# A change to a kernel

A Trainium2 kernel in raw Bass for eight cores. Each change is traced through the code before it is run; then its result is given, and at the end why.

## The inputs

The reference program's inputs, by name, type and shape, before any split over the cores:

~~~text
L0_attn_x: float32 [2, 4096, 4096]
L0_attn_Wq: float32 [4096, 4096]
L0_attn_Wk: float32 [128, 4096]
L0_attn_Wv: float32 [128, 4096]
L0_attn_Wo: float32 [4096, 4096]
L0_ffn_base_W: float32 [4096, 4096]
L0_ffn_router_W: float32 [8, 4096]
L0_ffn_lora_A: float32 [8, 4096, 16]
L0_ffn_lora_B: float32 [8, 16, 4096]
~~~

## The kernel

This version passes the check below. Parts that the changes do not touch are left out, as marked.

~~~python
import contextlib
import numpy as np
import concourse.bass as bass
import concourse.mybir as mybir
from concourse.bass_utils import run_bass_kernel_spmd
F32 = mybir.dt.float32
BF16 = mybir.dt.bfloat16
AF = mybir.ActivationFunctionType
ALU = mybir.AluOpType
D = 4096
DH = 128
H = 32
TOWN = 1024
TEXT = 1536
NT = 8
NTX = 12
OC = 512
NSLAB = D // OC
EPS = 1e-5
SCALE = 1.0 / float(np.sqrt(DH))
NCORES = 8
XO = [2, 3, 4, 5, 6, 7, 8, 9, 0, 1, 10, 11]
NQF = 4
UNITS = ([(h, 0) for h in range(NQF)] + [(h, 1) for h in range(NQF)]
         + [(h, f) for h in range(NQF, H) for f in range(2)])
UNIT_AT = {u: n for n, u in enumerate(UNITS)}
NSTEP = 64
GAPS = [5, 5, 3, 5, 4, 2, 4, 3]
LAST_FILL = -(-(len(UNITS) - 2 * NQF) * 32 // sum(GAPS))
GAPS_END = [2, 2, 1, 1, 1, 1, 1, 1]
D_EARLY = 30
BK = [6, 7, 0, 1, 2, 3, 4, 5]
def _rope_cache(S=4096, Dh=DH, base=10000.0):
    inv_freq = 1.0 / base ** (np.arange(0, Dh, 2, dtype=np.float32) / Dh)
    t = np.arange(S, dtype=np.float32)
    f = np.outer(t, inv_freq)
    cos = np.zeros((S, Dh), dtype=np.float32)
    sin = np.zeros((S, Dh), dtype=np.float32)
    cos[:, 0::2] = np.cos(f); cos[:, 1::2] = np.cos(f)
    sin[:, 0::2] = np.sin(f); sin[:, 1::2] = np.sin(f)
    return cos, sin
def _rope_places():
    out = [([], [], []) for _ in range(NSTEP)]
    done, u = 0, 2 * NQF
    for i in range(LAST_FILL):
        for k, n in enumerate(GAPS):
            done += n
            while u < len(UNITS) and done >= 32 * (u - 2 * NQF + 1):
                out[i][0 if k < 2 else 1 if k < 7 else 2].append(u)
                u += 1
    assert u == len(UNITS)
    return out
def build_program():
    nc = bass.Bass("TRN2", target_bir_lowering=False)
    def din(name, shape, dt=F32):
        return nc.dram_tensor(name, list(shape), dt, kind="ExternalInput").ap()
# ... lines 57 to 60 left out
    wo_p = din("wo_p", (32 * 128, D))
    base_p = din("base_p", (32 * 128, D))
    ra_p = din("ra_p", (128, 32 * 136))
    b_all = din("b_all", (128, D))
    cos_o = din("cos_o", (128, TOWN))
    sin_o = din("sin_o", (128, TOWN))
    cos_h = din("cos_h", (128, 512))
    sin_h = din("sin_h", (128, 512))
    kbias = din("kbias", (128, 24))
    alphas = din("alphas", (128, 16))
    identity = din("identity", (128, 128))
    out_hbm = nc.dram_tensor("out", [TOWN, D], F32, kind="ExternalOutput").ap()
    x1_dram = nc.dram_tensor("x1_scratch", [TOWN, D], BF16, kind="Internal").ap()
    R1 = 16384 + 64
    R2 = R1 + 65536
    W0 = R2 + 65536
    X0 = W0 + 4 * 8192
    CONST = X0 + 47168
    def sb(name, shape, dt, off):
        return nc.alloc_sbuf_tensor_at(name, list(shape), dt, offset=off)
    ln1T = sb("ln1T", (128, 32, TOWN), BF16, R1)
    y = sb("y", (128, NT, D), BF16, R1)
    xst = [sb(f"xst{i}", (128, D), F32, R2 + 16384 * i) for i in range(2)]
    xt = [sb(f"xt{i}", (128, D), BF16, R2 + 32768 + 8192 * i) for i in range(2)]
    lnh = [sb(f"lnh{i}", (128, 32, 128), BF16, R2 + 49152 + 8192 * i) for i in range(2)]
    attn_T = sb("attn_T", (128, 32, TOWN), BF16, R2)
    ln2T = sb("ln2T", (128, 32, TOWN), BF16, R2)
    woff = [W0 + 8192 * i for i in range(4)] + [X0, X0 + 8192]
    wq_s = [sb(f"wq{i}", (128, 32, 128), BF16, woff[i]) for i in range(4)]
    wp_s = [sb(f"wp{i}", (128, 8, OC), BF16, woff[i]) for i in range(6)]
    wk_s = sb("wk_s", (128, 32, 128), BF16, X0)
    wv_s = sb("wv_s", (128, 32, 128), BF16, X0 + 8192)
    sig = [sb(f"sig{i}", (128, 6, 512), BF16, X0 + 6144 * i) for i in range(2)]
    bl = [sb(f"bl{i}", (128, 2, 2, 128), BF16, X0 + 12288 + 1024 * i) for i in range(2)]
    at1 = [sb(f"at1_{i}", (128, 128), F32, X0 + 14336 + 512 * i) for i in range(2)]
    at2 = [sb(f"at2_{i}", (128, 128), F32, X0 + 15360 + 512 * i) for i in range(2)]
    q_s = [sb(f"q{i}", (128, 2, TOWN), BF16, X0 + 16384 + 4096 * i) for i in range(3)]
    cosh_s = sb("cosh_s", (128, 512), F32, X0 + 16384 + 8192)
    sinh_s = sb("sinh_s", (128, 512), F32, X0 + 16384 + 10240)
    kT = sb("kT", (128, TEXT), BF16, X0 + 28672)
    v1 = sb("v1", (128, NTX, 130), BF16, X0 + 31744)
    coso_s = sb("coso_s", (128, TOWN), F32, X0 + 34880)
    sino_s = sb("sino_s", (128, TOWN), F32, X0 + 38976)
    rt1 = sb("rt1", (128, 512), F32, X0 + 43072)
    rt2 = sb("rt2", (128, 512), F32, X0 + 45120)
    ra_s = sb("ra_s", (128, 32, 136), BF16, X0 + 16384)
    xre = [sb(f"xre{i}", (128, D), BF16, X0 + 25088 + 8192 * i) for i in range(2)]
    brd = [sb(f"brd{i}", (128, OC), BF16, X0 + 41472 + 1024 * i) for i in range(2)]
    midgT = sb("midgT", (128, NT, 128), BF16, X0 + 43520)
    midg = [sb(f"midg{i}", (128, 128), BF16, X0 + 45568 + 256 * i) for i in range(2)]
    bny_a = sb("bny_a", (128, 4, 8, 6), F32, X0 + 46080)
    OST = [X0 + 4096 * i for i in range(4)] + [X0 + 16384, X0 + 20480]
    ost = [sb(f"ost{i}", (128, 1024), F32, OST[i]) for i in range(6)]
    identB = sb("identB", (128, 128), BF16, CONST)
    kbias_s = sb("kbias_s", (128, 24), F32, CONST + 256)
    alpha_s = sb("alpha_s", (128, 4, 2, 2), F32, CONST + 352)
    eps_s = sb("eps_s", (128, 1), F32, CONST + 416)
    bnf = [sb(f"bnf{i}", (128, 8, 6), F32, CONST + 448 + 192 * i) for i in range(2)]
    bny_b = sb("bny_b", (128, 4, 8, 6), F32, CONST + 832)
    small = sb("small", (128, 78), F32, CONST + 1600)
    mv = [small[:, 2 * i:2 * i + 2] for i in range(4)]
    lnv = [small[:, 8 + i:9 + i] for i in range(4)]
    rstd = [small[:, 12 + i:13 + i] for i in range(4)]
    nmr = [small[:, 16 + i:17 + i] for i in range(4)]
    rc4 = small[:, 20:24].rearrange("p (a b) -> p a b", a=2)
    u4 = [small[:, 24 + 4 * i:28 + 4 * i].rearrange("p (a b) -> p a b", a=2) for i in range(2)]
    u12 = [small[:, 32 + 2 * i:34 + 2 * i] for i in range(2)]
    m8 = small[:, 36:44]
# ... lines 129 to 135 left out
    ps_all = es.enter_context(nc.psum_tensor("ps_all", [128, 4096], F32))
    ps = [ps_all[:, 512 * i:512 * (i + 1)] for i in range(8)]
    psb = [p.bitcast(BF16) for p in ps]
    def bny(t):
        return bny_a[:, t, :, :] if t < 4 else bny_b[:, t - 4, :, :]
    sem = lambda name: nc.alloc_semaphore(name=name)
    s_ident = sem("s_ident")
    s_cst = sem("s_cst")
    s_rope = sem("s_rope")
    s_one = sem("s_one")
    s_x = [[sem(f"s_x{b}{p}") for p in range(2)] for b in range(2)]
    s_wkv = sem("s_wkv")
    s_w = [sem(f"s_w{i}") for i in range(6)]
    s_ra = sem("s_ra")
    s_brd = [sem("s_brd0"), sem("s_brd1")]
    s_xre = [sem("s_xre0"), sem("s_xre1")]
    s_x1w = [sem("s_x1w0"), sem("s_x1w1")]
    s_x1r = [sem("s_x1r0"), sem("s_x1r1")]
    s_out = [sem(f"s_out{i}") for i in range(6)]
    s_ch = sem("s_ch")
    s_var = sem("s_var")
    s_lnl = sem("s_lnl")
    s_rs = sem("s_rs")
    s_nm = sem("s_nm")
    s_apv = sem("s_apv")
    s_aps = sem("s_aps")
    s_t1 = sem("s_t1")
    s_t1e = sem("s_t1e")
    s_kv = sem("s_kv")
    s_kfree = sem("s_kfree")
    s_kr = sem("s_kr")
    s_ve = sem("s_ve")
    s_q = sem("s_q")
    s_qf = sem("s_qf")
# ... lines 170 to 177 left out
    s_pev = sem("s_pev")
    s_wf = sem("s_wf")
    s_v1 = sem("s_v1")
    s_r1 = sem("s_r1")
    s_n1 = sem("s_n1")
    s_ap1 = sem("s_ap1")
    s_add = sem("s_add")
    s_v2 = sem("s_v2")
    s_r2 = sem("s_r2")
    s_ap2 = sem("s_ap2")
    s_t2 = sem("s_t2")
    s_t2e = sem("s_t2e")
    s_rt = sem("s_rt")
    s_dl = sem("s_dl")
    s_ex = sem("s_ex")
    s_mg = sem("s_mg")
    s_mt = sem("s_mt")
    s_mte = sem("s_mte")
    s_ymm = sem("s_ymm")
    s_yev = sem("s_yev")
    s_vf = sem("s_vf")
    s_rf = sem("s_rf")
    s_nf = sem("s_nf")
    s_apf = sem("s_apf")
    s_fadd = sem("s_fadd")
    def x_at(k):
        return 16 * (k // 2 + 1)
    def w_head(h):
        return 16 * (h // 4 + 1)
    def w_piece(p):
        return 16 * ((8 if p % 6 < 4 else 0) + p // 6 + 1)
    def last_unit(h):
        return UNIT_AT[(h, 1)]
    def ln_of(d, k):
        if k < 8:
            return ln1T[:, d, k * 128:(k + 1) * 128]
        return lnh[k & 1][:, d, :]
    def sync_body(e):
        def x_tile(k):
            if k >= 2:
                e.wait_ge(s_apv, k - 1)
                e.wait_ge(s_aps, k - 1)
            for p in range(2):
                e.dma_start(out=xst[k & 1][:, 2048 * p:2048 * (p + 1)],
                            in_=x_ext[XO[k] * 128:(XO[k] + 1) * 128, 2048 * p:2048 * (p + 1)]
                            ).then_inc(s_x[k & 1][p], 16)
# ... lines 224 to 232 left out
        for k in range(3, NTX):
            x_tile(k)
        for t in range(NT):
            e.wait_ge(s_add, t + 1)
            e.dma_start(out=x1_dram[t * 128:(t + 1) * 128, :], in_=y[:, t, :]).then_inc(s_x1w[t & 1], 16)
        for t in range(2):
            if t == 0:
                e.wait_ge(s_x1w[0], 64)
                e.wait_ge(s_x1w[1], 64)
            e.dma_start(out=xre[t][:, :], in_=x1_dram[t * 128:(t + 1) * 128, :]).then_inc(s_x1r[t], 16)
        for t in range(NT):
            for p in range(4):
                n = 4 * t + p
                e.wait_ge(s_fadd, n + 1)
                e.dma_start(out=out_hbm[t * 128:(t + 1) * 128, 1024 * p:1024 * (p + 1)],
                            in_=ost[n % 6][:, :]).then_inc(s_out[n % 6], 16)
            if t + 2 < NT:
                e.dma_start(out=xre[t & 1][:, :], in_=x1_dram[(t + 2) * 128:(t + 3) * 128, :]
                            ).then_inc(s_x1r[t & 1], 16)
        for i in range(6):
            e.wait_ge(s_out[i], 16 * ((32 - i + 5) // 6))
        e.nop()
    def gpsimd_body(e):
        def head(h):
            e.dma_start(out=wq_s[h % 4].rearrange("p a b -> p (a b)"),
                        in_=wq_p[h * 128:(h + 1) * 128, :]).then_inc(s_w[h % 4], 16)
        def piece(p):
            src = wo_p if p < 32 else base_p
            r = (p % 32) * 128
            if p >= 6:
                s, k = (p - 6) // 4, (p - 6) % 4
                if k < 3:
                    e.wait_ge(s_wf, 3 * s + k + 1)
                elif s < 8:
                    e.wait_ge(s_pmm, 8 * (s + 1))
                else:
                    e.wait_ge(s_ymm, 8 * (s - 7))
            e.dma_start(out=wp_s[p % 6].rearrange("p a b -> p (a b)"),
                        in_=src[r:r + 128, :]).then_inc(s_w[p % 6], 16)
        def rider(s):
            if s >= 2:
                e.wait_ge(s_ymm, 8 * (s - 1))
            e.dma_start(out=brd[s & 1][:, :], in_=b_all[:, s * OC:(s + 1) * OC]).then_inc(s_brd[s & 1], 16)
        def residual(t):
            if t >= 2:
                e.wait_ge(s_add, t - 1)
            e.dma_start(out=xre[t & 1][:, :], in_=x_ext[(t + 2) * 128:(t + 3) * 128, :]
                        ).then_inc(s_xre[t & 1], 16)
        e.dma_start(out=identB[:, :], in_=identity[:, :]).then_inc(s_ident, 16)
        e.wait_ge(s_x[0][1], x_at(0))
        e.dma_start(out=wk_s.rearrange("p a b -> p (a b)"), in_=wk_p[:, :]).then_inc(s_wkv, 16)
        e.dma_start(out=wv_s.rearrange("p a b -> p (a b)"), in_=wv_p[:, :]).then_inc(s_wkv, 16)
        for h in range(NQF):
            e.wait_ge(s_x[h & 1][1], x_at(h + 2))
            head(h)
        for h in range(4, H):
            e.wait_ge(s_q, last_unit(h - 4) + 1)
            head(h)
        for p in range(4):
            e.wait_ge(s_q, last_unit(28 + p) + 1)
            piece(p)
        e.wait_ge(s_at, NSTEP)
        piece(4)
        piece(5)
        e.dma_start(out=ra_s.rearrange("p a b -> p (a b)"), in_=ra_p[:, :]).then_inc(s_ra, 16)
        rider(0)
        rider(1)
        residual(0)
        residual(1)
        for p in range(6, 34):
            piece(p)
        for t in range(2, 5):
            residual(t)
        for p in range(34, 38):
            piece(p)
        for t in range(5, NT):
            residual(t)
        for p in range(38, 64):
            piece(p)
            s = (p - 38) // 4 + 2
            if (p - 38) % 4 == 3 and s < NSLAB:
                rider(s)
    def tensor_body(e):
        def q_units(units):
            for h, f in units:
                u = UNIT_AT[(h, f)]
                bank = ps[6 + (u & 1)]
                if u >= 2:
                    e.wait_ge(s_qf, u - 1)
                if f == 0:
                    e.wait_ge(s_w[h % 4], w_head(h))
                if u in (0, NQF):
                    e.wait_ge(s_t1e, 16 * (f + 1))
                for d in range(32):
                    m = e.matmul(bank[:, :], wq_s[h % 4][:, d, :], ln1T[:, d, 512 * f:512 * (f + 1)],
                                 start=(d == 0), stop=(d == 31))
                    if d == 31:
                        m.then_inc(s_q)
                    yield
        def fill(gen, n):
            for _ in range(n):
                next(gen, None)
# ... lines 335 to 376 left out
        def scores(i, j):
            hp, c = i // 4, i % 4
            n = 6 * i + j
            if j == 0 and c == 0:
                e.wait_ge(s_qr, last_unit(2 * hp + 1) + 1)
            if n >= 3:
                e.wait_ge(s_sig, n - 2)
            e.matmul(ps[n % 3].rearrange("p (h q) -> p h q", h=2),
                     kT[:, 256 * c + 128 * j:256 * c + 128 * j + 128],
                     q_s[hp % 3][:, :, 256 * c:256 * c + 256], start=True, stop=True).then_inc(s_sc)
        def av(i, h):
            c = i % 4
# ... lines 389 to 401 left out
        def at_transposes(i):
            e.wait_ge(s_bl, 4 * (i + 1))
            if i >= 1:
                e.wait_ge(s_ate, i)
            for h in range(2):
                for qh in range(2):
                    n = 2 * h + qh
                    m = e.transpose(psb[5][:, n * 128:(n + 1) * 128], bl[i & 1][:, h, qh, :], identB[:, :])
            m.then_inc(s_at)
        def o_mm(s, t, d):
            p = 4 * s + d // 8
            if t == 0 and d % 8 == 0:
                e.wait_ge(s_w[p % 6], w_piece(p))
            if d == 0 and s > 0:
                e.wait_ge(s_pev, 8 * (s - 1) + t + 1)
            m = e.matmul(ps[BK[t]][:, :], attn_T[:, d, t * 128:(t + 1) * 128], wp_s[p % 6][:, d % 8, :],
                         start=(d == 0), stop=(d == 31))
            if d == 31:
                m.then_inc(s_pmm)
            elif t == 7 and d % 8 == 7:
                m.then_inc(s_wf)
        def o_early(t):
            if t < 2:
                e.wait_ge(s_qf, len(UNITS))
            for d in range(D_EARLY):
                if d == 0 or d == 28:
                    e.wait_ge(s_ate, 56 if d == 0 else 60)
                o_mm(0, t, d)
                yield
        def o_first_two():
            yield from o_early(0)
            yield from o_early(1)
# ... lines 434 to 485 left out
        def t2_fill(r, f):
            i = 4 * r + f
            if f == 0:
                e.wait_ge(s_ap2, r + 1)
            e.wait_ge(s_pev, 56 + (i & 1) + 1) if i < 2 else e.wait_ge(s_t2e, i - 1)
            for j in range(8):
                d = 8 * f + j
                m = e.transpose(psb[6 + (i & 1)][:, j * 128:(j + 1) * 128], y[:, r, d * 128:(d + 1) * 128],
                                identB[:, :])
            m.then_inc(s_t2)
        def router(r):
            e.wait_ge(s_t2e, 4 * (r + 1))
            if r == 0:
                e.wait_ge(s_ra, 16)
                e.wait_ge(s_pev, 56 + 3)
            else:
                e.wait_ge(s_mg, r)
            for d in range(32):
                m = e.matmul(ps[0][:, 0:136], ln2T[:, d, r * 128:(r + 1) * 128], ra_s[:, d, :],
                             start=(d == 0), stop=(d == 31))
            m.then_inc(s_rt)
        def mid_transpose(r):
            e.wait_ge(s_mg, r + 1)
            e.wait_ge(s_pev, 56 + 4) if r == 0 else e.wait_ge(s_mte, r)
            e.transpose(psb[1][:, 0:128], midg[r & 1][:, :], identB[:, :]).then_inc(s_mt)
        def b_bank(s, t):
            return ps[2 + t % 4] if s == 0 else ps[BK[t]]
        def b_mm(s, t, d):
            p = 32 + 4 * s + d // 8
            if t == 0 and d % 8 == 0:
                e.wait_ge(s_w[p % 6], w_piece(p))
            if d == 0:
                if s == 0:
                    e.wait_ge(s_pev, 56 + 5 + t) if t < 4 else e.wait_ge(s_yev, t - 3)
                elif s == 1:
                    e.wait_ge(s_yev, 8)
                else:
                    e.wait_ge(s_yev, 8 * (s - 1) + t + 1)
            m = e.matmul(b_bank(s, t)[:, :], ln2T[:, d, t * 128:(t + 1) * 128], wp_s[p % 6][:, d % 8, :],
                         start=(d == 0), stop=False)
            if t == 7 and d % 8 == 7 and d < 31:
                m.then_inc(s_wf)
        def b_rider(s, t):
            if t == 0:
                e.wait_ge(s_brd[s & 1], 16 * (s // 2 + 1))
            if s == 0:
                e.wait_ge(s_mte, t + 1)
            e.matmul(b_bank(s, t)[:, :], midgT[:, t, :], brd[s & 1][:, :],
                     start=False, stop=True).then_inc(s_ymm)
        for t in range(NT):
            for d in range(32):
                o_mm(NSLAB - 1, t, d)
            if t == 4:
                for f in range(4):
# ... lines 540 to 547 left out
        for t in range(NT):
            r = t + 2
            for d in range(8):
                b_mm(0, t, d)
            if r < NT:
                t2_fill(r, 0)
                t2_fill(r, 1)
            for d in range(8, 16):
                b_mm(0, t, d)
            if r < NT:
                t2_fill(r, 2)
            for d in range(16, 24):
                b_mm(0, t, d)
            if r < NT:
                t2_fill(r, 3)
            for d in range(24, 32):
                b_mm(0, t, d)
            if r < NT:
                router(r)
            if t + 1 < NT:
                mid_transpose(t + 1)
            b_rider(0, t)
        for s in range(1, NSLAB - 1):
            for k in range(4):
                for t in range(NT):
                    for d in range(8 * k, 8 * k + 8):
                        b_mm(s, t, d)
                    if k == 3:
                        b_rider(s, t)
        for t in range(NT):
            for d in range(32):
                b_mm(NSLAB - 1, t, d)
            b_rider(NSLAB - 1, t)
    def vector_body(e):
        ch = 0
        def step(inst):
            nonlocal ch
            inst.then_inc(s_ch)
            ch += 1
        def k_rope(k):
            kb = ps[2 + (k & 1)]
            own = k < 8
            c0 = (k if own else k - 8) * 128
            cs, sn = (coso_s, sino_s) if own else (cosh_s, sinh_s)
            e.wait_ge(s_kv, k + 1)
            if k == 0:
                e.wait_ge(s_rope, 64)
            e.tensor_mul(rt1[:, 0:128], kb[:, 0:128], cs[:, c0:c0 + 128])
# ... lines 596 to 600 left out
        def q_rope(u):
            h, f = UNITS[u]
            bank = ps[6 + (u & 1)]
            c0 = 512 * f
            hp = h // 2
            if hp >= 3:
                e.wait_ge(s_sc, 6 * (4 * (hp - 3) + 4))
            e.wait_ge(s_q, u + 1)
            e.tensor_mul(rt1[:, :], bank[:, :], coso_s[:, c0:c0 + 512])
            e.tensor_mul(rt2[0:64, :], bank[64:128, :], sino_s[64:128, c0:c0 + 512])
            e.tensor_mul(rt2[64:128, :], bank[0:64, :], sino_s[0:64, c0:c0 + 512]).then_inc(s_qf)
            e.wait_ge(s_qf, u + 1)
            e.tensor_add(q_s[hp % 3][:, h & 1, c0:c0 + 512], rt1[:, :], rt2[:, :]).then_inc(s_qr)
# ... lines 614 to 618 left out
        for k in range(NTX + 2):
            if k < NTX:
                p, b = k & 1, xst[k & 1]
                for j in range(8):
                    if j % 4 == 0:
                        e.wait_ge(s_x[p][j // 4], x_at(k))
                    m = e.bn_stats(bnf[p][:, j, :], b[:, j * 512:(j + 1) * 512])
                step(m)
                e.wait_ge(s_ch, ch)
                e.bn_aggr(mv[p][:, :], bnf[p][:, :, :]).then_inc(s_var)
            if k >= 2:
                k_rope(k - 2)
            if k < NTX:
                e.wait_ge(s_rs, k + 1)
                e.tensor_scalar(nmr[p][:, :], mv[p][:, 0:1], rstd[p][:, :], -1.0,
                                ALU.mult, ALU.mult).then_inc(s_nm)
                if k >= 2:
                    e.wait_ge(s_t1, 4 * (k - 1))
                e.tensor_scalar(xt[p][:, 0:2048], b[:, 0:2048], mv[p][:, 0:1], rstd[p][:, :],
                                ALU.subtract, ALU.mult).then_inc(s_apv)
            if 5 <= k:
# ... lines 640 to 646 left out
        def blend(i, h):
# ... lines 648 to 650 left out
            e.wait_ge(s_av, n + 1)
            step(e.reciprocal(rc4[:, :, :], sums))
            e.wait_ge(s_ch, ch)
            step(e.tensor_mul(u4[w][:, :, :], rc4[:, :, :], alpha_s[:, c, :, :]))
            e.wait_ge(s_ch, ch)
            step(e.tensor_add(u12[w][:, :], u4[w][:, :, 0], u4[w][:, :, 1]))
            for qh in range(2):
                step(e.tensor_scalar(at1[qh][:, :], ps[3 + qh][:, 0:128], u4[w][:, qh, 0:1], None, ALU.mult))
            for qh in range(2):
                e.wait_ge(s_ch, ch - 1 + qh)
                step(e.scalar_tensor_tensor(at2[qh][:, :], ps[3 + qh][:, 129:257], u12[w][:, qh:qh + 1],
                                            at1[qh][:, :], ALU.mult, ALU.add))
            if h == 0 and i >= 2:
                e.wait_ge(s_at, i - 1)
            for qh in range(2):
                e.wait_ge(s_ch, ch - 1 + qh)
                e.scalar_tensor_tensor(bl[i & 1][:, h, qh, :], ps[3 + qh][:, 258:386], u4[w][:, qh, 1:2],
                                       at2[qh][:, :], ALU.mult, ALU.add).then_inc(s_bl)
        e.wait_ge(s_cst, 32)
# ... lines 670 to 678 left out
        def y_stats(s, t):
            e.wait_ge(s_pev, 8 * s + t + 1)
            step(e.bn_stats(bny(t)[:, s, :], y[:, t, s * OC:(s + 1) * OC]))
        for s in range(NSLAB - 1):
            for t in range(NT):
                y_stats(s, t)
        def choose(r):
            lg = ps[0][:, 128:136]
            e.wait_ge(s_rt, r + 1)
            step(e.max(m8[:, :], lg))
            e.wait_ge(s_ch, ch)
            e.tensor_scalar(dlg[:, :], lg, m8[:, 0:1], None, ALU.subtract).then_inc(s_dl)
            e.wait_ge(s_ex, r + 1)
            step(e.scalar_tensor_tensor(gate[:, :], lg, m8[:, 1:2], edl[:, :], ALU.is_ge, ALU.mult))
            e.wait_ge(s_ch, ch)
            step(e.reduce_sum(gsum[:, :], gate[:, :], mybir.AxisListType.X))
            e.wait_ge(s_ch, ch)
            step(e.reciprocal(rgs[:, :], gsum[:, :]))
            e.wait_ge(s_ch, ch)
            step(e.tensor_scalar(w8[:, :], gate[:, :], rgs[:, :], 2.0, ALU.mult, ALU.mult))
            e.wait_ge(s_ch, ch)
            if r >= 2:
                e.wait_ge(s_mt, r - 1)
            e.tensor_mul(midg[r & 1].rearrange("p (a b) -> p a b", a=8),
                         ps[0][:, 0:128].rearrange("p (a b) -> p a b", a=8),
                         w8[:, :].unsqueeze(2).broadcast_to([128, 8, 16])).then_inc(s_mg)
        for t in range(NT + 1):
            p = t & 1
            if t < NT:
                y_stats(NSLAB - 1, t)
                e.wait_ge(s_ch, ch)
                e.bn_aggr(mv[p][:, :], bny(t)).then_inc(s_v1)
            if t >= 1:
                u = t - 1
# ... lines 713 to 715 left out
            if t < NT:
                e.wait_ge(s_r1, t + 1)
                e.tensor_scalar(nmr[p][:, :], mv[p][:, 0:1], rstd[p][:, :], -1.0,
                                ALU.mult, ALU.mult).then_inc(s_n1)
            if t >= 1:
                e.wait_ge(s_add, u + 1)
                for j in range(8):
                    m = e.bn_stats(bnf[u & 1][:, j, :], y[:, u, j * 512:(j + 1) * 512])
                step(m)
                e.wait_ge(s_ch, ch)
                e.bn_aggr(mv[2 + (u & 1)][:, :], bnf[u & 1][:, :, :]).then_inc(s_v2)
                e.wait_ge(s_r2, u + 1)
                e.wait_ge(s_x1w[u & 1], 16 * (u // 2 + 1))
                e.tensor_scalar(y[:, u, :], y[:, u, :], mv[2 + (u & 1)][:, 0:1], rstd[2 + (u & 1)][:, :],
                                ALU.subtract, ALU.mult).then_inc(s_ap2)
            if t >= 3:
                choose(t - 3)
        choose(6)
        choose(7)
        def z_stats(s, t):
            e.wait_ge(s_yev, 8 * s + t + 1)
            step(e.bn_stats(bny(t)[:, s, :], y[:, t, s * OC:(s + 1) * OC]))
        for s in range(NSLAB - 1):
            for t in range(NT):
                z_stats(s, t)
        def last_add(t, p):
            n = 4 * t + p
            e.wait_ge(s_apf, n + 1)
            if p == 0:
                e.wait_ge(s_x1r[t & 1], 16 * (t // 2 + 1))
            o = ost[n % 6]
            e.tensor_add(o[:, :], o[:, :], xre[t & 1][:, 1024 * p:1024 * (p + 1)]).then_inc(s_fadd)
        for t in range(NT + 1):
            p = t & 1
            if t < NT:
                z_stats(NSLAB - 1, t)
                e.wait_ge(s_ch, ch)
                e.bn_aggr(mv[p][:, :], bny(t)).then_inc(s_vf)
            if t >= 1:
                last_add(t - 1, 0)
            if t < NT:
                e.wait_ge(s_rf, t + 1)
                e.tensor_scalar(nmr[p][:, :], mv[p][:, 0:1], rstd[p][:, :], -1.0,
                                ALU.mult, ALU.mult).then_inc(s_nf)
            if t >= 1:
                for q in range(1, 4):
                    last_add(t - 1, q)
    def scalar_body(e):
        nln = 0
        def rstd_of(i):
            nonlocal nln
            e.activation(out=lnv[i][:, :], in_=mv[i][:, 1:2], func=AF.Ln, bias=eps_s[:, :]).then_inc(s_lnl)
            nln += 1
            e.wait_ge(s_lnl, nln)
            return e.activation(out=rstd[i][:, :], in_=lnv[i][:, :], func=AF.Exp, scale=-0.5)
        e.wait_ge(s_one, 1)
        for k in range(NTX + 1):
            if k < NTX:
# ... lines 774 to 777 left out
                if k >= 2:
                    e.wait_ge(s_t1, 4 * (k - 1))
                e.activation(out=xt[p][:, 2048:4096], in_=xst[p][:, 2048:4096], func=AF.Identity,
                             scale=rstd[p][:, :], bias=nmr[p][:, :]).then_inc(s_aps)
                for f in range(4):
                    i = 4 * k + f
                    dst = (ln1T[:, 8 * f:8 * f + 8, k * 128:(k + 1) * 128] if k < 8
                           else lnh[k & 1][:, 8 * f:8 * f + 8, :])
                    if k >= 10 and f == 0:
                        e.wait_ge(s_kv, k - 1)
                    e.wait_ge(s_t1, i + 1)
                    e.activation(out=dst, in_=psb[i & 1].rearrange("p (a b) -> p a b", a=8),
                                 func=AF.Copy).then_inc(s_t1e)
            if k >= 1:
                e.wait_ge(s_kv, k)
                e.activation(out=v1[:, XO[k - 1], 1:129], in_=ps[4 + ((k - 1) & 1)][:, 0:128],
                             func=AF.Copy).then_inc(s_ve)
        def sigmoid(i, j):
            n = 6 * i + j
            c = i % 4
            if j == 0 and i >= 2:
                e.wait_ge(s_av, 2 * (i - 1))
            e.wait_ge(s_sc, n + 1)
            e.activation(out=sig[i & 1][:, j, :], in_=ps[n % 3], func=AF.Sigmoid, scale=SCALE,
                         bias=kbias_s[:, c * 6 + j:c * 6 + j + 1]).then_inc(s_sig)
        def at_evict(i):
            hp, c = i // 4, i % 4
            e.wait_ge(s_at, i + 1)
            e.activation(out=attn_T[:, 2 * hp:2 * hp + 2, 256 * c:256 * c + 256],
                         in_=psb[5][:, 0:512].rearrange("p (h q) -> p h q", h=2),
                         func=AF.Copy).then_inc(s_ate)
        e.wait_ge(s_cst, 32)
        for j in range(6):
# ... lines 811 to 821 left out
        def o_evict(s, t):
            e.wait_ge(s_pmm, 8 * s + t + 1)
            e.activation(out=y[:, t, s * OC:(s + 1) * OC], in_=ps[BK[t]], func=AF.Copy).then_inc(s_pev)
        def norm1(t):
            p = t & 1
            e.wait_ge(s_v1, t + 1)
            rstd_of(p).then_inc(s_r1)
            e.wait_ge(s_n1, t + 1)
            e.activation(out=y[:, t, :], in_=y[:, t, :], func=AF.Identity, scale=rstd[p][:, :],
                         bias=nmr[p][:, :]).then_inc(s_ap1)
        def norm2(t):
            e.wait_ge(s_v2, t + 1)
            rstd_of(2 + (t & 1)).then_inc(s_r2)
        def t2_evict(r):
            for f in range(4):
                i = 4 * r + f
                e.wait_ge(s_t2, i + 1)
                e.activation(out=ln2T[:, 8 * f:8 * f + 8, r * 128:(r + 1) * 128],
                             in_=psb[6 + (i & 1)].rearrange("p (a b) -> p a b", a=8),
                             func=AF.Copy).then_inc(s_t2e)
        def expo(r):
            e.wait_ge(s_dl, r + 1)
            e.activation(out=edl[:, :], in_=dlg[:, :], func=AF.Exp).then_inc(s_ex)
        def mid_evict(r):
            e.wait_ge(s_mt, r + 1)
            e.activation(out=midgT[:, r, :], in_=psb[1][:, 0:128], func=AF.Copy).then_inc(s_mte)
        def z_evict(s, t):
            bank = ps[2 + t % 4] if s == 0 else ps[BK[t]]
            e.wait_ge(s_ymm, 8 * s + t + 1)
            e.activation(out=y[:, t, s * OC:(s + 1) * OC], in_=bank, func=AF.Copy).then_inc(s_yev)
        for s in range(NSLAB - 1):
            for t in range(NT):
                o_evict(s, t)
        L = NSLAB - 1
        o_evict(L, 0)
        norm1(0)
        o_evict(L, 1)
        o_evict(L, 2)
        norm1(1)
        o_evict(L, 3)
        norm2(0)
        o_evict(L, 4)
        norm1(2)
        t2_evict(0)
        o_evict(L, 5)
# ... lines 867 to 873 left out
        for i in range(4, NT + 1):
# ... lines 875 to 877 left out
            if i >= 5:
                z_evict(0, i - 5)
            t2_evict(i - 2)
            norm2(i - 1)
            expo(i - 3)
        mid_evict(5)
        z_evict(0, 4)
        t2_evict(7)
        expo(6)
        mid_evict(6)
        z_evict(0, 5)
        expo(7)
        mid_evict(7)
        z_evict(0, 6)
        z_evict(0, 7)
        for s in range(1, NSLAB - 1):
            for t in range(NT):
                z_evict(s, t)
        for t in range(NT):
            p = t & 1
            z_evict(NSLAB - 1, t)
            e.wait_ge(s_vf, t + 1)
            rstd_of(p).then_inc(s_rf)
            e.wait_ge(s_nf, t + 1)
            for q in range(4):
                n = 4 * t + q
                if n >= 6:
                    e.wait_ge(s_out[n % 6], 16 * (n // 6))
                e.activation(out=ost[n % 6][:, :], in_=y[:, t, 1024 * q:1024 * (q + 1)], func=AF.Identity,
                             scale=rstd[p][:, :], bias=nmr[p][:, :]).then_inc(s_apf)
    block = nc.Block()
    with block:
        block.sync(sync_body)
        block.gpsimd(gpsimd_body)
        block.tensor(tensor_body)
        block.vector(vector_body)
        block.scalar(scalar_body)
    es.close()
    return nc
def _pieces(wT):
    return np.ascontiguousarray(wT.reshape(4, 8, 128, 8, 512).transpose(3, 0, 2, 1, 4).reshape(32 * 128, D))
def _host_inputs(inputs):
    x = np.asarray(inputs["L0_attn_x"])
    Wq = np.asarray(inputs["L0_attn_Wq"]); Wk = np.asarray(inputs["L0_attn_Wk"])
    Wv = np.asarray(inputs["L0_attn_Wv"]); Wo = np.asarray(inputs["L0_attn_Wo"])
    baseW = np.asarray(inputs["L0_ffn_base_W"]); routerW = np.asarray(inputs["L0_ffn_router_W"])
    loraA = np.asarray(inputs["L0_ffn_lora_A"]); loraB = np.asarray(inputs["L0_ffn_lora_B"])
    wq_p = np.ascontiguousarray(Wq.reshape(H, 128, 32, 128).transpose(0, 3, 2, 1).reshape(H * 128, D))
    wk_p = np.ascontiguousarray(Wk.reshape(128, 32, 128).transpose(2, 1, 0).reshape(128, D))
    wv_p = np.ascontiguousarray(Wv.reshape(128, 32, 128).transpose(2, 1, 0).reshape(128, D))
    wo_p = _pieces(Wo.T)
    base_p = _pieces(baseW.T)
    ra = np.concatenate([loraA.transpose(1, 0, 2).reshape(D, 128), routerW.T], axis=1)
    ra_p = np.ascontiguousarray(ra.reshape(32, 128, 136).transpose(1, 0, 2).reshape(128, 32 * 136))
    b_all = np.ascontiguousarray(loraB.reshape(128, D))
    cos, sin = _rope_cache()
    sinx = np.concatenate([sin[:, 64:], -sin[:, :64]], axis=1)
    identity = np.eye(128, dtype=np.float32)
    lin = np.linspace(0.0, 1.0, 256, dtype=np.float32)
    in_maps = []
    for core in range(NCORES):
        b, q = core // 4, core % 4
        t0 = 1024 * q
        lo = max(0, t0 - 256); hi = min(4096, t0 + 1280)
        rows = slice(lo - (t0 - 256), hi - (t0 - 256))
        x_ext_a = np.zeros((TEXT, D), dtype=np.float32)
        x_ext_a[rows] = x[b, lo:hi]
        cosk = np.zeros((TEXT, DH), dtype=np.float32)
        sink = np.zeros((TEXT, DH), dtype=np.float32)
        cosk[rows] = cos[lo:hi]
        sink[rows] = sinx[lo:hi]
        own = slice(256, 1280)
        halo = np.r_[0:256, 1280:1536]
        kbias_a = np.zeros((128, 24), dtype=np.float32)
        if q == 3:
            kbias_a[:, 3 * 6 + 4] = -30000.0
            kbias_a[:, 3 * 6 + 5] = -30000.0
        alpha_a = np.zeros((128, 4, 2, 2), dtype=np.float32)
        for c in range(4):
            a = lin.copy()
            if q == 0 and c == 0:
                a = np.ones(256, dtype=np.float32)
            for qh in range(2):
                alpha_a[:, c, qh, 0] = 1.0 - a[qh * 128:(qh + 1) * 128]
                alpha_a[:, c, qh, 1] = a[qh * 128:(qh + 1) * 128]
        in_maps.append({
            "x_ext": x_ext_a, "wq_p": wq_p, "wk_p": wk_p, "wv_p": wv_p, "wo_p": wo_p,
            "base_p": base_p, "ra_p": ra_p, "b_all": b_all,
            "cos_o": np.ascontiguousarray(cosk[own].T), "sin_o": np.ascontiguousarray(sink[own].T),
            "cos_h": np.ascontiguousarray(cosk[halo].T), "sin_h": np.ascontiguousarray(sink[halo].T),
            "kbias": kbias_a, "alphas": alpha_a.reshape(128, 16), "identity": identity,
        })
    return in_maps
def kernel(**inputs):
    in_maps = _host_inputs(inputs)
    nc = build_program()
    res = run_bass_kernel_spmd(nc, in_maps, core_ids=list(range(NCORES)))
    out = np.empty((2, 4096, D), dtype=np.float32)
    for core in range(NCORES):
        b, q = core // 4, core % 4
        out[b, 1024 * q:1024 * (q + 1)] = res.results[core]["out"]
    return out
~~~

## The check

Each version is built for the chip and then run in the instruction-level simulator with its race detector on. The run must end, and the outputs must be finite and agree with the reference within bounds. A version can fail by a data race, a semaphore race, a deadlock, NaN or inf, wrong values, a read of memory that it has not written, or a refusal by the build. The simulator fills memory that was never written with NaN and refuses most reads of bytes that still belong to an earlier tile.

## Change 1, to the kernel above

~~~diff
--- before.py
+++ after.py
@@ -29,6 +29,8 @@
 LAST_FILL = -(-(len(UNITS) - 2 * NQF) * 32 // sum(GAPS))
 GAPS_END = [2, 2, 1, 1, 1, 1, 1, 1]
 D_EARLY = 30
+NFULL = 6
+ZC = 3328
 BK = [6, 7, 0, 1, 2, 3, 4, 5]
 def _rope_cache(S=4096, Dh=DH, base=10000.0):
     inv_freq = 1.0 / base ** (np.arange(0, Dh, 2, dtype=np.float32) / Dh)
@@ -80,6 +82,7 @@
         return nc.alloc_sbuf_tensor_at(name, list(shape), dt, offset=off)
     ln1T = sb("ln1T", (128, 32, TOWN), BF16, R1)
     y = sb("y", (128, NT, D), BF16, R1)
+    zt = sb("zt", (128, NT, ZC), BF16, R1)
     xst = [sb(f"xst{i}", (128, D), F32, R2 + 16384 * i) for i in range(2)]
     xt = [sb(f"xt{i}", (128, D), BF16, R2 + 32768 + 8192 * i) for i in range(2)]
     lnh = [sb(f"lnh{i}", (128, 32, 128), BF16, R2 + 49152 + 8192 * i) for i in range(2)]
@@ -88,6 +91,7 @@
     woff = [W0 + 8192 * i for i in range(4)] + [X0, X0 + 8192]
     wq_s = [sb(f"wq{i}", (128, 32, 128), BF16, woff[i]) for i in range(4)]
     wp_s = [sb(f"wp{i}", (128, 8, OC), BF16, woff[i]) for i in range(6)]
+    wh_s = [sb(f"wh{i}", (128, 16, OC // 2), BF16, woff[i]) for i in range(6)]
     wk_s = sb("wk_s", (128, 32, 128), BF16, X0)
     wv_s = sb("wv_s", (128, 32, 128), BF16, X0 + 8192)
     sig = [sb(f"sig{i}", (128, 6, 512), BF16, X0 + 6144 * i) for i in range(2)]
@@ -109,8 +113,10 @@
     midgT = sb("midgT", (128, NT, 128), BF16, X0 + 43520)
     midg = [sb(f"midg{i}", (128, 128), BF16, X0 + 45568 + 256 * i) for i in range(2)]
     bny_a = sb("bny_a", (128, 4, 8, 6), F32, X0 + 46080)
-    OST = [X0 + 4096 * i for i in range(4)] + [X0 + 16384, X0 + 20480]
-    ost = [sb(f"ost{i}", (128, 1024), F32, OST[i]) for i in range(6)]
+    OST = [R1 + 53248 + 4096 * i for i in range(3)] + [X0 + 16384, X0 + 20480]
+    ost = [sb(f"ost{i}", (128, 1024), F32, OST[i]) for i in range(5)]
+    BNZ = [X0 + 46080 + 256 * i for i in range(4)] + [CONST + 832 + 256 * i for i in range(3)] + [X0 + 24576]
+    bnz = [sb(f"bnz{i}", (128, 9, 6), F32, BNZ[i]) for i in range(8)]
     identB = sb("identB", (128, 128), BF16, CONST)
     kbias_s = sb("kbias_s", (128, 24), F32, CONST + 256)
     alpha_s = sb("alpha_s", (128, 4, 2, 2), F32, CONST + 352)
@@ -151,7 +157,7 @@
     s_xre = [sem("s_xre0"), sem("s_xre1")]
     s_x1w = [sem("s_x1w0"), sem("s_x1w1")]
     s_x1r = [sem("s_x1r0"), sem("s_x1r1")]
-    s_out = [sem(f"s_out{i}") for i in range(6)]
+    s_out = [sem(f"s_out{i}") for i in range(5)]
     s_ch = sem("s_ch")
     s_var = sem("s_var")
     s_lnl = sem("s_lnl")
@@ -195,6 +201,9 @@
     s_mte = sem("s_mte")
     s_ymm = sem("s_ymm")
     s_yev = sem("s_yev")
+    s_ta = sem("s_ta")
+    s_tb = sem("s_tb")
+    s_tfree = sem("s_tfree")
     s_vf = sem("s_vf")
     s_rf = sem("s_rf")
     s_nf = sem("s_nf")
@@ -245,12 +254,12 @@
                 n = 4 * t + p
                 e.wait_ge(s_fadd, n + 1)
                 e.dma_start(out=out_hbm[t * 128:(t + 1) * 128, 1024 * p:1024 * (p + 1)],
-                            in_=ost[n % 6][:, :]).then_inc(s_out[n % 6], 16)
+                            in_=ost[n % 5][:, :]).then_inc(s_out[n % 5], 16)
             if t + 2 < NT:
                 e.dma_start(out=xre[t & 1][:, :], in_=x1_dram[(t + 2) * 128:(t + 3) * 128, :]
                             ).then_inc(s_x1r[t & 1], 16)
-        for i in range(6):
-            e.wait_ge(s_out[i], 16 * ((32 - i + 5) // 6))
+        for i in range(5):
+            e.wait_ge(s_out[i], 16 * ((32 - i + 4) // 5))
         e.nop()
     def gpsimd_body(e):
         def head(h):
@@ -261,7 +270,9 @@
             r = (p % 32) * 128
             if p >= 6:
                 s, k = (p - 6) // 4, (p - 6) % 4
-                if k < 3:
+                if p == 63:
+                    e.wait_ge(s_ymm, 8 * (NFULL + 1))
+                elif k < 3:
                     e.wait_ge(s_wf, 3 * s + k + 1)
                 elif s < 8:
                     e.wait_ge(s_pmm, 8 * (s + 1))
@@ -567,17 +578,50 @@
             if t + 1 < NT:
                 mid_transpose(t + 1)
             b_rider(0, t)
-        for s in range(1, NSLAB - 1):
+        for s in range(1, NFULL):
             for k in range(4):
                 for t in range(NT):
                     for d in range(8 * k, 8 * k + 8):
                         b_mm(s, t, d)
                     if k == 3:
                         b_rider(s, t)
+        for k in range(2):
+            p = 56 + k
+            for t in range(NT):
+                if t == 0:
+                    e.wait_ge(s_w[p % 6], w_piece(p))
+                if k == 0:
+                    e.wait_ge(s_yev, 8 * (NFULL - 1) + t + 1)
+                for d in range(16):
+                    m = e.matmul(ps[BK[t]][:, 0:256], ln2T[:, 16 * k + d, t * 128:(t + 1) * 128],
+                                 wh_s[p % 6][:, d, :], start=(k == 0 and d == 0), stop=False)
+                if k == 0 and t == 7:
+                    m.then_inc(s_wf)
+                if k == 1:
+                    if t == 0:
+                        e.wait_ge(s_brd[0], 16 * 4)
+                    e.matmul(ps[BK[t]][:, 0:256], midgT[:, t, :], brd[0][:, 0:256],
+                             start=False, stop=True).then_inc(s_ymm)
         for t in range(NT):
+            ba, bb = ps[BK[2 * (t % 4)]], ps[BK[2 * (t % 4) + 1]]
+            e.wait_ge(s_yev, 8 * NFULL + 2 * t + 2) if t < 4 else e.wait_ge(s_tfree, t - 3)
             for d in range(32):
-                b_mm(NSLAB - 1, t, d)
-            b_rider(NSLAB - 1, t)
+                p = 58 + d // 8
+                if t == 0 and d % 8 == 0:
+                    e.wait_ge(s_w[p % 6], w_piece(p))
+                e.matmul(ba[:, :], ln2T[:, d, t * 128:(t + 1) * 128], wp_s[p % 6][:, d % 8, :],
+                         start=(d == 0), stop=False)
+            if t == 0:
+                e.wait_ge(s_brd[1], 16 * 4)
+            e.matmul(ba[:, :], midgT[:, t, :], brd[1][:, :], start=False, stop=True).then_inc(s_ta)
+            for d in range(32):
+                p = 62 + d // 16
+                if t == 0 and d % 16 == 0:
+                    e.wait_ge(s_w[p % 6], w_piece(p))
+                e.matmul(bb[:, 0:256], ln2T[:, d, t * 128:(t + 1) * 128], wh_s[p % 6][:, d % 16, :],
+                         start=(d == 0), stop=False)
+            e.matmul(bb[:, 0:256], midgT[:, t, :], brd[0][:, 256:512],
+                     start=False, stop=True).then_inc(s_tb)
     def vector_body(e):
         ch = 0
         def step(inst):
@@ -734,23 +778,28 @@
         choose(7)
         def z_stats(s, t):
             e.wait_ge(s_yev, 8 * s + t + 1)
-            step(e.bn_stats(bny(t)[:, s, :], y[:, t, s * OC:(s + 1) * OC]))
-        for s in range(NSLAB - 1):
+            step(e.bn_stats(bnz[t][:, s, :], zt[:, t, s * OC:min((s + 1) * OC, ZC)]))
+        for s in range(NFULL + 1):
             for t in range(NT):
                 z_stats(s, t)
         def last_add(t, p):
             n = 4 * t + p
             e.wait_ge(s_apf, n + 1)
+            if p == 3:
+                e.wait_ge(s_tfree, t + 1)
             if p == 0:
                 e.wait_ge(s_x1r[t & 1], 16 * (t // 2 + 1))
-            o = ost[n % 6]
+            o = ost[n % 5]
             e.tensor_add(o[:, :], o[:, :], xre[t & 1][:, 1024 * p:1024 * (p + 1)]).then_inc(s_fadd)
         for t in range(NT + 1):
             p = t & 1
             if t < NT:
-                z_stats(NSLAB - 1, t)
+                e.wait_ge(s_ta, t + 1)
+                e.bn_stats(bnz[t][:, 7, :], ps[BK[2 * (t % 4)]][:, :])
+                e.wait_ge(s_tb, t + 1)
+                step(e.bn_stats(bnz[t][:, 8, :], ps[BK[2 * (t % 4) + 1]][:, 0:256]))
                 e.wait_ge(s_ch, ch)
-                e.bn_aggr(mv[p][:, :], bny(t)).then_inc(s_vf)
+                e.bn_aggr(mv[p][:, :], bnz[t][:, :, :]).then_inc(s_vf)
             if t >= 1:
                 last_add(t - 1, 0)
             if t < NT:
@@ -848,7 +897,8 @@
         def z_evict(s, t):
             bank = ps[2 + t % 4] if s == 0 else ps[BK[t]]
             e.wait_ge(s_ymm, 8 * s + t + 1)
-            e.activation(out=y[:, t, s * OC:(s + 1) * OC], in_=bank, func=AF.Copy).then_inc(s_yev)
+            c1 = min((s + 1) * OC, ZC)
+            e.activation(out=zt[:, t, s * OC:c1], in_=bank[:, 0:c1 - s * OC], func=AF.Copy).then_inc(s_yev)
         for s in range(NSLAB - 1):
             for t in range(NT):
                 o_evict(s, t)
@@ -890,21 +940,29 @@
         mid_evict(7)
         z_evict(0, 6)
         z_evict(0, 7)
-        for s in range(1, NSLAB - 1):
+        for s in range(1, NFULL + 1):
             for t in range(NT):
                 z_evict(s, t)
         for t in range(NT):
             p = t & 1
-            z_evict(NSLAB - 1, t)
             e.wait_ge(s_vf, t + 1)
             rstd_of(p).then_inc(s_rf)
             e.wait_ge(s_nf, t + 1)
             for q in range(4):
                 n = 4 * t + q
-                if n >= 6:
-                    e.wait_ge(s_out[n % 6], 16 * (n // 6))
-                e.activation(out=ost[n % 6][:, :], in_=y[:, t, 1024 * q:1024 * (q + 1)], func=AF.Identity,
-                             scale=rstd[p][:, :], bias=nmr[p][:, :]).then_inc(s_apf)
+                o = ost[n % 5]
+                if n >= 5:
+                    e.wait_ge(s_out[n % 5], 16 * (n // 5))
+                if q < 3:
+                    e.activation(out=o[:, :], in_=zt[:, t, 1024 * q:1024 * (q + 1)], func=AF.Identity,
+                                 scale=rstd[p][:, :], bias=nmr[p][:, :]).then_inc(s_apf)
+                else:
+                    e.activation(out=o[:, 0:256], in_=zt[:, t, 3072:ZC], func=AF.Identity,
+                                 scale=rstd[p][:, :], bias=nmr[p][:, :])
+                    e.activation(out=o[:, 256:768], in_=ps[BK[2 * (t % 4)]], func=AF.Identity,
+                                 scale=rstd[p][:, :], bias=nmr[p][:, :]).then_inc(s_apf)
+                    e.activation(out=o[:, 768:1024], in_=ps[BK[2 * (t % 4) + 1]][:, 0:256], func=AF.Identity,
+                                 scale=rstd[p][:, :], bias=nmr[p][:, :]).then_inc(s_tfree)
     block = nc.Block()
     with block:
         block.sync(sync_body)
@@ -914,8 +972,11 @@
         block.scalar(scalar_body)
     es.close()
     return nc
-def _pieces(wT):
-    return np.ascontiguousarray(wT.reshape(4, 8, 128, 8, 512).transpose(3, 0, 2, 1, 4).reshape(32 * 128, D))
+def _pieces(wT, rows=8):
+    c = D // rows
+    n = wT.shape[1] // c
+    w = wT.reshape(32 // rows, rows, 128, n, c).transpose(3, 0, 2, 1, 4)
+    return np.ascontiguousarray(w.reshape(n * 32 // rows * 128, D))
 def _host_inputs(inputs):
     x = np.asarray(inputs["L0_attn_x"])
     Wq = np.asarray(inputs["L0_attn_Wq"]); Wk = np.asarray(inputs["L0_attn_Wk"])
@@ -926,10 +987,12 @@
     wk_p = np.ascontiguousarray(Wk.reshape(128, 32, 128).transpose(2, 1, 0).reshape(128, D))
     wv_p = np.ascontiguousarray(Wv.reshape(128, 32, 128).transpose(2, 1, 0).reshape(128, D))
     wo_p = _pieces(Wo.T)
-    base_p = _pieces(baseW.T)
+    base_p = np.concatenate([_pieces(baseW[:3072].T), _pieces(baseW[3072:ZC].T, 16),
+                             _pieces(baseW[ZC:3840].T), _pieces(baseW[3840:].T, 16)])
     ra = np.concatenate([loraA.transpose(1, 0, 2).reshape(D, 128), routerW.T], axis=1)
     ra_p = np.ascontiguousarray(ra.reshape(32, 128, 136).transpose(1, 0, 2).reshape(128, 32 * 136))
-    b_all = np.ascontiguousarray(loraB.reshape(128, D))
+    b_all = loraB.reshape(128, D)
+    b_all = np.ascontiguousarray(np.concatenate([b_all[:, :ZC], b_all[:, 3840:], b_all[:, ZC:3840]], axis=1))
     cos, sin = _rope_cache()
     sinx = np.concatenate([sin[:, 64:], -sin[:, :64]], axis=1)
     identity = np.eye(128, dtype=np.float32)
~~~

### Trace

**Step 1. The hunks in order.**
- Constants `NFULL = 6` and `ZC = 3328`.
- `zt` (128, 8, 3328) bf16 at R1, an alias of `y`. `wh_s` aliases the six weight slots.
- `ost` goes from six to five buffers, three of them moved behind `zt`. `bnz` is eight new statistics buffers.
- `s_out` shrinks to five; `s_ta`, `s_tb`, `s_tfree` are new.
- Sync: `n % 5` and new final counts.
- gpsimd: piece 63 has its own wait.
- PE: slabs 1 to 5 as before, then a 256-column slab 6, then a per-t tail of 512 + 256 columns in two banks.
- Vector: `z_stats` reads `zt`; the tail statistics come from PSUM; `last_add` waits for `s_tfree`.
- Scalar: `z_evict` writes `zt`; the tail normalises from `zt` and PSUM.
- Host: `_pieces(rows)`, `base_p` and `b_all` reordered.

**Step 2. Does `zt` overwrite live `y`?** A `zt` row is 6656 bytes, a `y` row 8192. `z_evict(0,t)` writes 1024 bytes at 6656t: t=0 in y row 0; t=1 at 6656 to 7680, row 0; t=2 at 13312, row 1; t=3 at 19968, row 2; t=4 at 26624, row 3; t=5 at 33280, row 4; t=6 at 39936 to 40960, the exact end of row 4; t=7 at 46592, row 5. Every row touched is at most t. The last readers of row r are its transposes, `t2_fill(r)`, which precede `b_rider(0, t)` on PE for every r ≤ t+2. The evict waits `s_ymm >= t+1`, and the Trainium skill's TensorE page says matmuls complete in program order. The x1 store of that row finished earlier, since the vector apply waits `s_x1w` before `s_ap2`. Slabs from 1 on come after all transposes. Closed by `e.wait_ge(s_ymm, 8 * s + t + 1)`.

**Step 3. The moved buffers.** `zt` ends at 8·6656 = 53248; `ost` 0 to 2 run from there to 65536, the end of `y`. They are first written in the tail, behind `s_vf`, hence behind every transpose. `ost` 3 and 4 fill X0+16384 to 24576, and `bnz[7]` takes 24576 to 24792, all inside `ra_s` (ends 25088), with `xre` next. The last router is r=7 in PE's trip t=5; the first `bnz[7]` write waits `s_yev >= 8`, behind `b_rider(0,7)`. Closed.
`bnz` 0 to 3 end at X0+46848+216 = 47064, below 47168. `bnz` 4 to 6 end at CONST+1560, below `small` at 1600. The `bny` bytes they reuse were last read by the `bn_aggr` before `s_v1`; vector later waited `s_r1`, which scalar raises after `s_v1`. No space is added.

**Step 4. Weights: layout and refill.** `baseW[:3072]` gives 24 pieces, p=32 to 55. The 256-column parts give n=1, reshape (2,16,128,1,256), two pieces each: 56, 57 and 62, 63. The 512-column part gives 58 to 61. `wh_s[..][:, d, :]` therefore finds input block 16k+d.
Refills: 58 waits `s_wf >= 40`, slab 5's first quarter (3·13+1). 61 waits `s_ymm >= 48`. 62 reuses slot 2 of piece 56 and waits `s_wf >= 43`: fourteen slabs give 42, and `if k == 0 and t == 7` gives the 43rd after the last use of 56. 63 reuses slot 3 of piece 57 and waits 8·7 = 56, the end of slab 6. Load counts: slot 4 at p=58 is 10 loads, `w_piece` 160; slot 2 at p=62 is 8+11 = 19 loads, and the formula gives 19·16. Closed.

**Step 5. Riders.** Reordered `b_all` columns 3072 to 3583 are original 3072:3328 then 3840:4096; the last 512 are 3328:3840. So `brd[0][:, 0:256]` serves slab 6, `brd[0][:, 256:512]` serves `bb`, and `brd[1]` serves `ba`. Each buffer gets four loads, so 64 is the right wait. Rider 6 waits `s_ymm >= 40` (slab 4 done), rider 7 waits 48. No later load overwrites either. gpsimd's order 57, rider 6, 58 to 61, rider 7, 62, 63 needs only earlier PE work, so no cycle arises there.

**Step 6. PSUM banks.** Slab 6 opens `BK[t]` after `s_yev >= 41+t`, when slab 5's bank t is evicted; eight groups sit in eight banks. The tail uses banks (6,7), (0,1), (2,3), (4,5), then repeats. For t=0 it waits 50, the evictions of slab 6's t=0 and 1, exactly banks 6 and 7; for t=3 it waits 56. For t=4 it waits `s_tfree >= 1`.
Does that cover all readers of banks 6 and 7? Vector's two `bn_stats` precede `s_vf`; scalar reads after `s_vf`, and the inc sits on its last PSUM read. The `ba` read is earlier on ScalarE, a strict FIFO by the skill. Vector reads `ba` while PE fills `bb`, another bank, and vector's t+1 reads use other banks than scalar's t reads. Closed, with no collision.

**Step 7. Statistics.** Slots 0 to 5 cover 512 columns each, slot 6 covers 256 (3072 to 3328), slot 7 covers 512, slot 8 covers 256: 4096 in all. All nine slots are written before `bn_aggr`, behind `wait_ge(s_ch, ch)`. The slot-7 write has no increment, but slot 8's follows it on the same queue, as with the eight `bn_stats` whose last one alone steps. VectorE may read fp32 PSUM, and each instruction has one PSUM input. Does `bn_aggr` weight chunks of unequal size? The Trainium skill does not say; a six-value record per chunk leaves room for counts, but this is a residual risk.

**Step 8. Does the tail hang with five buffers?** Scalar at t writes n=4t to 4t+3 and waits for the stores of n-5, up to 4t-2 = (t-1, 2). `last_add(t-1, 0)` precedes `s_nf` t+1, and adds 1 to 3 follow it without needing scalar's t. n=4t needs 4t-5 = (t-2, 3), done in the previous vector trip. At t=1, n=5 needs store 0, n=6 store 1, n=7 store 2: reachable. At t=7, n=31 needs store 26 = (6,2): reachable. `last_add(t-1, 3)` waits `s_tfree >= t`, scalar's previous trip. PE at t=7 needs `s_tfree >= 4`, which needs stores to n=10, added in vector trip 3. No cycle.
`16 * (n // 5)` is 16 for n=5 to 9 and 32 for n=10. Final counts (36-i)//5 give 7, 7, 6, 6, 6, sum 32. One store per slot is in flight at a time.

**Step 9. Remaining scalar reads.** `s_apf` still rises four times per t; the third part of q=3 raises `s_tfree`, and `last_add` with p=3 waits for both. `o` columns 0:256, 256:768 and 768:1024 match the true output columns. Scalar's read of `zt` after its own writes is ordered by `s_vf`, because vector passed `s_yev >= 56` first. `nmr` and `rstd` keep their handshakes. The left-out parts of `scalar_body` and `sync_body` are not judged.

**Step 10. Weighing.** No fault was found. The riskiest new access is `z_evict(0, t)` into bytes of other `y` rows, closed by `s_ymm` behind the transposes; next is PSUM reuse at t=4, closed by `s_tfree`. What stays open is the unequal chunk aggregation. The forecast is a pass.

Verdict before the run: it passes the check (chance of passing: 86 in 100).

### Result

The version read memory that it had not written, or went out of bounds.

~~~text
RuntimeError: Attempt to read data for sbuf tensor wh2_66 (id: 29) accessed memory that's potentially conflicting with
  - wp2_60 (line 82, 
~~~

## Trying a fix

The message, cut after `line 82,`, refuses a read through `wh2` because the same bytes are held by `wp2`. The suffixes 66 and 60 and id 29 are not part of the names given in the kernel. `wh_s[i]` and `wp_s[i]` share `woff[i]`, but `piece` always loads through `wp_s[p % 6]`. Slab 6 first reads piece 56, and 56 % 6 = 2: it reads through the new alias `wh_s[2]` what was written as `wp2`. Waits and layout do not settle that ownership. The change's new PE readers set the fault off. Piece 57 in slot 3, and 62 and 63 in slots 2 and 3, have the same slip. The load must name the tensor its readers use; choosing that in `piece` mends all four. `zt`, `bnz` and `ost` are written and read under their own names.

~~~diff
--- before.py
+++ after.py
@@ -279,5 +279,6 @@
                 else:
                     e.wait_ge(s_ymm, 8 * (s - 7))
-            e.dma_start(out=wp_s[p % 6].rearrange("p a b -> p (a b)"),
+            dst = wh_s if p in (56, 57, 62, 63) else wp_s
+            e.dma_start(out=dst[p % 6].rearrange("p a b -> p (a b)"),
                         in_=src[r:r + 128, :]).then_inc(s_w[p % 6], 16)
         def rider(s):
~~~

All four half-width pieces are now written and read as `wh_s`, while 58 to 61 stay `wp_s`. Both shapes flatten to 4096 elements, so bytes, semaphore counts and space remain the same. Slots 2 and 3 are not reloaded as `wp_s` after piece 57. The chief risk is a second fault in the previously unreached tail: unequal `bn_stats` chunks, or PSUM reuse. The counts recounted there close, so a pass is likely. Chance of passing: 87 in 100.

The patched version passed the check.

The run confirms that writing pieces 56, 57, 62 and 63 under the name they are read by satisfies the check, and that no second fault stood behind the refusal in the simulator. The patched version was not run on a chip. The patch only quiets the check: addresses, bytes, waits and counts are those of the failing version. It gives up no overlap and no part of the change.

## Why change 1 failed

The check refuses most reads of bytes that still belong to an earlier tile; that rule comes from the statement of the check. Before the change, in the printed lines, each weight load and the matmuls that used it named the same tensor.

Only the checker objects. The Trainium skill's SBUF page describes an operand as one start address with step and count pairs, so an allocation's name does not reach the engine. The load is awaited by `e.wait_ge(s_w[p % 6], w_piece(p))`.

The trace in hindsight. The forecast of a pass was wrong, and step 4 is where it failed. It followed the half-width pieces through host layout, refill waits and load counts, and took equal addresses to be enough. It never asked under which name the bytes had been written.

Step 1 had already recorded that `wh_s` aliases the six weight slots. Set beside that, the unchanged load in `piece` would have shown a tensor that is read and never written.

The recounted numbers in steps 2 to 8 hold, including the waits 40, 43, 48 and 56 and the store counts 7, 7, 6, 6, 6. Step 7's open question about unequal chunks was not the fault; the patched version keeps those chunks and passed in the simulator. Step 10's "No fault was found" falls with step 4, and so does its ranking of risks, which names `z_evict(0, t)` and the PSUM reuse and leaves out the reads through `wh_s`.

To carry over. When a change adds a second tensor allocation over an existing buffer to read it in another shape, find the line that writes those bytes under the new name; if the only writer uses the old name, this check refuses most such reads even when address, layout and waits are right.
